# A change to a kernel

A Trainium2 kernel in raw Bass. Each change is traced through the code before it is run; then its result is given, and at the end why.

## The inputs

The reference program's inputs, by name, type and shape:

~~~text
x: float32 [2, 256, 512]
ctx_4096: float32 [2, 512, 512]
L0_attn_Wq: float32 [512, 4096]
L0_attn_bq: float32 [4096]
L0_attn_Wk: float32 [512, 4096]
L0_attn_bk: float32 [4096]
L0_attn_Wv: float32 [512, 4096]
L0_attn_bv: float32 [4096]
L0_attn_Wo: float32 [4096, 512]
L0_attn_bo: float32 [512]
L0_attn_gq: float32 [4096]
L0_attn_gk: float32 [4096]
L0_xattn_x1_scale: float32 [1]
L0_xattn_x1_zp: float32 [1]
L0_xattn_x2_scale: float32 [1]
L0_xattn_x2_zp: float32 [1]
L0_ffn_base_W: float32 [512, 512]
L0_ffn_base_b: float32 [512]
L0_ffn_router_W: float32 [15, 512]
L0_ffn_router_b: float32 [15]
L0_ffn_A: float32 [8, 16, 512]
L0_ffn_B: float32 [8, 512, 16]
L0_ffn_expert_map: int32 [15]
~~~

## The kernel

This version passes the check below. Parts that the changes do not touch are left out, as marked.

~~~python
from contextlib import ExitStack
import concourse.bass as bass
from concourse import mybir
F32 = mybir.dt.float32
F32R = mybir.dt.float32r
BF16 = mybir.dt.bfloat16
I32 = mybir.dt.int32
ALU = mybir.AluOpType
ACT = mybir.ActivationFunctionType
AX = mybir.AxisListType
P = 128
B, S, D = 2, 256, 512
T = B * S
NT = T // P
NC = D // P
SKV = 512
NH, DH = 32, 128
NP = NH // 2
# ... lines 19 to 21 left out
NE, RK, NR = 8, 16, 15
RA = P + NR + 1
EPS_LN, EPS_RMS = 1e-5, 1e-6
ROUND = 12582912.0
MID = 128.0
QMIN, QMAX = 0.0, 255.0
U1 = 2 * NH
def decoder_layer(nc, x, ctx_t, wk, wq, wv, wo, bk, bq, bv, bo, gk, gq, qscal, ra_w, base_b, router_b, bm_w,
                  expert_map, out):
    st = ExitStack()
    with st:
        def sem(name):
            return st.enter_context(nc.semaphore(name))
# ... lines 35 to 46 left out
        def here(name, shape, dt, at=None):
            return place(name, shape, dt, at)[0]
# ... lines 49 to 68 left out
        ident = here("ident", [P, P], F32)
        ident_b = here("ident_b", [P, P], BF16)
# ... lines 71 to 76 left out
        mhalf = here("mhalf", [P, NT], F32)
# ... lines 78 to 84 left out
        stats = here("stats", [P, NT, 6], F32)
        mv = here("mv", [P, NT, 2], F32)
        vare = here("vare", [P, NT], F32)
        rstd = here("rstd", [P, NT], F32)
        sc = here("sc", [P, 8], F32)
# ... lines 90 to 97 left out
        KS = T * 4
        x_res = here("x_res", [P, NT, D], F32, k_at)
        ctx_f = here("ctx_f", [P, B * NC, SKV], F32, k_at + 4 * KS)
        ctx_q = here("ctx_q", [P, B * NC, SKV], BF16, k_at + 12 * KS)
        ra_f = here("ra_f", [P, NC * RA], F32, k_at + 16 * KS)
        bm_f = here("bm_f", [P, D], F32, k_at + 18 * KS)
        bo_b = here("bo_b", [P, D], F32, k_at + 19 * KS)
        bb_b = here("bb_b", [P, D], F32, k_at + 20 * KS)
        rb_b = here("rb_b", [P, NR], F32, k_at + 21 * KS)
        em_i = here("em_i", [P, NR], I32, k_at + 21 * KS + 64)
        qs_b = here("qs_b", [P, 4], F32, k_at + 21 * KS + 128)
        xn = here("xn", [P, NT, D], F32, q_at)
        q1 = here("q1", [P, NT, D], BF16, q_at + 4 * KS)
        q1t = here("q1t", [P, NT, NC, P], BF16, q_at + 6 * KS)
        corr = here("corr", [P, B, SKV], F32, q_at + 8 * KS)
        hw = here("hw", [P, NT, P], F32, q_at + 10 * KS)
        ones_b = here("ones_b", [P, P], BF16, q_at + 11 * KS)
        small_at = q_at + 12 * KS
        emf = here("emf", [P, NR], F32, small_at)
        onehot = here("onehot", [P, NE, NR], F32, small_at + 128)
        logit = here("logit", [P, NT, NR], F32, small_at + 1024)
        pr = here("pr", [P, NT, NR], F32, small_at + 1536)
        top8 = here("top8", [P, NT, 8], F32, small_at + 2048)
        cut = here("cut", [P, NT, NR], F32, small_at + 2304)
# ... lines 122 to 128 stand in the diff
        ra_lo = here("ra_lo", [P, NC * RA], F32R, vl_at)
        bm_hi = here("bm_hi", [P, D], F32R, kh_at)
        bm_lo = here("bm_lo", [P, D], F32R, kl_at)
        hwt_hi = here("hwt_hi", [P, NT, P], F32R, qh_at)
        hwt_lo = here("hwt_lo", [P, NT, P], F32R, ql_at)
        acc = [bank(f"acc{t}", [P, D]) for t in range(NT)]
# ... lines 135 to 139 left out
        p_flat = [p_v[:].rearrange("p a b -> p (a b)"), p_s[:].rearrange("p a b -> p (a b)"),
# ... lines 141 to 151 left out
        w_hi_done = sem("w_hi_done")
        w_lo_dve = sem("w_lo_dve")
# ... lines 154 to 176 left out
        o_hi_done = sem("o_hi_done")
        o_lo_done = sem("o_lo_done")
        v_ready = sem("v_ready")
        v_hi_done = sem("v_hi_done")
        v_lo_done = sem("v_lo_done")
# ... lines 182 to 211 stand in the diff
        t_hwlo = sem("t_hwlo")
        t_y = sem("t_y")
        t_out = sem("t_out")
        def head(a, h):
            return a[:, bass.ds(h, 1), :].rearrange("p a t -> p (a t)")
# ... lines 217 to 224 left out
        def _(sp):
            for t in range(NT):
                sp.dma_start(xin[:, t, :], x[t]).then_inc(x_landed[t], 16)
            for r in range(4):
                sp.dma_start(raw[:, r, :], wk[r]).then_inc(w_landed[r], 16)
            for dst, src in ((bk_c, bk), (bq_c, bq), (bv_c, bv), (g_c, gk), (gq_c, gq)):
                sp.dma_start(dst[:], src).then_inc(const_landed, 16)
            def load_heads(w, i, before):
                for r in range(4):
                    sp.wait_ge(w_lo_dve, before + 4 * i + r - 3)
# ... lines 235 to 240 left out
            def load_wv(pair, c, n):
                sp.dma_start(raw[:, n, :], wv[bass.ds(2 * pair + c, 1)].rearrange("a p n -> (a p) n")
                             ).then_inc(w_landed[n], 16)
            def load_wo(h):
                sp.dma_start(raw[:, 1, :], wo[bass.ds(h, 1)].rearrange("a p n -> (a p) n")
                             ).then_inc(w_landed[1], 16)
            for n in range(4):
                sp.wait_ge(w_lo_dve, U1 - 3 + n if n < 2 else U1 + n - 1)
# ... lines 249 to 255 stand in the diff
                    if j % 2:
                        load_wo(2 * p + j // 2)
# ... lines 258 to 296 stand in the diff
                pe.wait_ge(t_lo, 1)
            hi = ra_hi[:].rearrange("p (c n) -> p c n", c=NC)
            lo = ra_lo[:].rearrange("p (c n) -> p c n", c=NC)
            tt = slice(t * P, (t + 1) * P)
            dst = acc[t][:, 0:RA]
            for c in range(NC):
                pe.matmul(dst, xnt_hi[:, c, tt], hi[:, c, :], start=(c == 0), stop=False)
                pe.matmul(dst, xnt_hi[:, c, tt], lo[:, c, :], start=False, stop=False)
                mm = pe.matmul(dst, xnt_lo[:, c, tt], hi[:, c, :], start=False, stop=(c == NC - 1))
            mm.then_inc(t_ra, 1)
        def base_out(pe, t):
# ... lines 308 to 314 stand in the diff
                for c in range(NC):
                    pe.matmul(dst, xnt_hi[:, c, tt], hi[:, c, :], start=(g == 0 and c == 0), stop=False,
                              skip_group_check=True)
                    pe.matmul(dst, xnt_hi[:, c, tt], lo[:, c, :], start=False, stop=False, skip_group_check=True)
                    pe.matmul(dst, xnt_lo[:, c, tt], hi[:, c, :], start=False, stop=False, skip_group_check=True)
        @block.tensor
        def _(pe):
            pe.wait_ge(consts_made, 1)
            for t in range(NT):
                pe.wait_ge(ln_done, t + 1)
                for c in range(NC):
                    mm = pe.transpose(acc[t][:, c * P:(c + 1) * P], xin[:, t, c * P:(c + 1) * P], ident[:])
                mm.then_inc(xt_ready, 1)
            def project(i, r, before):
# ... lines 329 to 334 left out
                for c in range(NC):
                    pe.matmul(acc[n][:], hi[:, c, :], xnt_hi[:, c, :], start=(c == 0), stop=False)
                    pe.matmul(acc[n][:], lo[:, c, :], xnt_hi[:, c, :], start=False, stop=False)
                    mm = pe.matmul(acc[n][:], hi[:, c, :], xnt_lo[:, c, :], start=False, stop=(c == NC - 1))
                mm.then_inc(proj_ready, 1)
            def sum_squares(sums, dst, n):
                pe.wait_ge(summed, n)
                for t in range(NT):
                    mm = pe.matmul(dst[:, t:t + 1], sums[:, t * P:(t + 1) * P], ones[:, 0:1],
# ... lines 344 to 362 left out
            def scores(h, b):
# ... lines 364 to 369 left out
                for a in range(2):
# ... lines 371 to 373 left out
                    mm = pe.matmul(p_s[:, a, :], q_hi[:, qa], k_lo[:, kb], start=False, stop=True)
                mm.then_inc(scores_ready, 1)
            def transpose_probs(s, b):
                pe.wait_ge(p_normed, s + 1)
                for m in range(2):
                    for a in range(2):
                        mm = pe.transpose(p_t[:, m, a * P:(a + 1) * P],
                                          probs[:, b, a, m * P:(m + 1) * P], ident[:])
                mm.then_inc(pt_ready, 1)
            def v_tile(pair, t, par, by, split):
# ... lines 384 to 390 left out
                for c in range(NC):
                    pe.matmul(p_v[:, t % 2, :], xnt_hi[:, c, tt], hi[:, c, :], start=(c == 0), stop=False)
                    pe.matmul(p_v[:, t % 2, :], xnt_hi[:, c, tt], lo[:, c, :], start=False, stop=False)
                    mm = pe.matmul(p_v[:, t % 2, :], xnt_lo[:, c, tt], hi[:, c, :], start=False,
                                   stop=(c == NC - 1))
                if t % 2:
                    mm.then_inc(v_ready, 1)
            def project_out(h, b, first, last):
                if b == 0:
                    pe.wait_ge(o_lo_done, h + 1)
                    pe.wait_ge(w_lo_pool, 2 * h + 2)
                for t in (2 * b, 2 * b + 1):
                    tt = slice(t * P, (t + 1) * P)
                    pe.matmul(acc[t][:], o_hi[:, tt], wo_hi[:], start=first, stop=False, skip_group_check=True)
# ... lines 405 to 411 stand in the diff
                pe.wait_ge(pt_lo_done, s + 1)
                for m in range(2):
                    cols = slice(hin * DH, (hin + 1) * DH)
                    vh, vl = v_hi[:, par, 2 * b + m, cols], v_lo[:, par, 2 * b + m, cols]
# ... lines 416 to 418 left out
                    mm = pe.matmul(dst, vh, pt_lo[:, m, :], start=False, stop=(m == 1))
                mm.then_inc(pv_done, 1)
            def pair(p, par, first=False, last=False):
                for j in range(4):
                    b = j % 2
                    h = 2 * p + j // 2
                    s = 2 * h + b
                    if not (last and j == 3):
                        scores(h + b, 1 - b)
                    transpose_probs(s, b)
                    if not last:
                        if first:
                            v_tile(p + 1, j, 1 - par, w_lo_dve, U1 + 4)
                        else:
# ... lines 433 to 438 stand in the diff
            v_tile(0, 0, 0, w_lo_dve, U1 + 2)
            v_tile(0, 1, 0, w_lo_dve, U1 + 2)
            scores(0, 0)
            sum_squares(acc_q, p_flat[2], U1)
            v_tile(0, 2, 0, w_lo_dve, U1 + 2)
            v_tile(0, 3, 0, w_lo_dve, U1 + 2)
            pe.wait_ge(ssq_out, 2)
            pair(0, 0, first=True)
            with pe.Fori(0, (NP - 2) // 2) as i:
# ... lines 448 to 488 stand in the diff
                pe.matmul(y, hwt_hi[:, t, :], bm_lo[:], start=False, stop=True, skip_group_check=True
                          ).then_inc(t_y, 1)
        @block.scalar
        def _(act):
            for t in range(NT):
                act.wait_ge(xt_ready, t + 1)
                act.copy(xnt_hi[:, :, t * P:(t + 1) * P], acc[t][:].rearrange("p (c n) -> p c n", c=NC)
                         ).then_inc(xt_hi, 1)
            def weights_hi(i, r, before, landed):
# ... lines 498 to 501 left out
                act.copy(w_hi[:, r % 2, 0:NC * DH], raw[:, r, :]).then_inc(w_hi_done, 1)
# ... lines 503 to 562 left out
            def pair(p, par, last=False):
                for j in range(4):
                    b = j % 2
                    h = 2 * p + j // 2
                    s = 2 * h + b
                    if b == 0 and not (isinstance(h, int) and h == 0):
                        act.wait_ge(pv_done, 2 * h)
                        act.activation(o_hi[:], p_o[:], ACT.Identity, bias=column(bv_c, h - 1)
                                       ).then_inc(o_hi_done, 1)
                    if b == 0 and not (last and j == 2):
                        act.wait_ge(scores_ready, 2 * h + 2)
                        split_k_hi(h + 1)
                        split_q_hi(h + 1)
                    act.wait_ge(pt_ready, s + 1)
                    act.copy(pt_hi[:], p_t[:]).then_inc(pt_hi_done, 1)
                    if not (last and j == 3):
                        exps(h + b, 1 - b)
                    if b == 1 and not last:
                        v_half_hi(p + 1, j // 2, 1 - par)
                    if b == 1:
                        act.wait_ge(w_landed[1], 16 * (NH // 2 + 3 + 2 * p + j // 2))
                        if not (isinstance(h, int) and h == 0):
                            act.wait_ge(wo_used, h)
# ... lines 586 to 591 stand in the diff
                pair(2 * i + 2, 0)
# ... lines 593 to 621 stand in the diff
            pool.memset(ident[:], 0.0).then_inc(made, 1)
            pool.memset(mhalf[:], -0.5).then_inc(made, 1)
            pool.memset(ones[:], 1.0).then_inc(made, 1)
            pool.memset(acc_k[:], 0.0).then_inc(made, 1)
            pool.memset(acc_q[:], 0.0).then_inc(made, 1)
            pool.wait_ge(made, 5)
# ... lines 628 to 634 left out
            pool.tensor_copy(ident_b[:], ident[:]).then_inc(consts_made, 1)
            def add_square(i, r, before, sums):
# ... lines 637 to 640 left out
                pool.tensor_tensor(sums[:], sums[:], square[:, r % 2, :], ALU.add).then_inc(summed, 1)
# ... lines 642 to 647 left out
            pool.tensor_tensor(rk_t[:], ssq[:], mhalf[:], ALU.pow).then_inc(rms_pow, 1)
# ... lines 649 to 653 left out
            def chunk_lo(dst, hi, slot, n):
                pool.wait_ge(w_hi_done, U1 + n + 1)
                pool.tensor_tensor(dst, raw[:, slot, :], hi, ALU.subtract).then_inc(w_lo_pool, 1)
# ... lines 657 to 659 left out
            def split_kq_lo(h):
                pool.wait_ge(kq_hi, 2 * h + 1)
                pool.tensor_tensor(k_lo[:], head(k_all, h), k_hi[:], ALU.subtract).then_inc(kq_lo, 1)
                pool.wait_ge(kq_hi, 2 * h + 2)
                pool.tensor_tensor(q_lo[:], head(q_all, h), q_hi[:], ALU.subtract).then_inc(kq_lo, 1)
            pool.wait_ge(ssq_out, 2)
            pool.tensor_tensor(rq_t[:], ssq[:], mhalf[:], ALU.pow).then_inc(rms_pow, 1)
            def pair(p, par, last=False):
                for j in range(4):
                    h = 2 * p + j // 2
                    if j % 2 == 0 and not (last and j == 2):
                        split_kq_lo(h + 1)
                    if j % 2:
# ... lines 673 to 692 stand in the diff
            def link(ins):
                nonlocal links
                links += 1
                ins.then_inc(chain, 1)
                dve.wait_ge(chain, links)
            def variance(src, t, ready):
                link(dve.bn_stats(stats[:, t, :], src))
                link(dve.bn_aggr(mv[:, t, :], stats[:, t, :]))
                dve.tensor_scalar(vare[:, t:t + 1], mv[:, t, 1:2], EPS_LN, None, ALU.add).then_inc(ready, 1)
            for t in range(NT):
                dve.wait_ge(x_landed[t], 16)
                variance(xin[:, t, :], t, ln_var)
                if t >= 1:
                    dve.wait_ge(gpow, t)
                    dve.tensor_scalar(xin[:, t - 1, :], xin[:, t - 1, :], mv[:, t - 1, 0:1], rstd[:, t - 1:t],
                                      ALU.subtract, ALU.mult).then_inc(ln_done, 1)
            dve.wait_ge(gpow, NT)
            dve.tensor_scalar(xin[:, NT - 1, :], xin[:, NT - 1, :], mv[:, NT - 1, 0:1], rstd[:, NT - 1:NT],
                              ALU.subtract, ALU.mult).then_inc(ln_done, 1)
            for t in range(NT):
                dve.wait_ge(xt_hi, t + 1)
                tt = slice(t * P, (t + 1) * P)
                dve.tensor_tensor(xnt_lo[:, :, tt], acc[t][:].rearrange("p (c n) -> p c n", c=NC),
                                  xnt_hi[:, :, tt], ALU.subtract).then_inc(xt_lo, 1)
# ... lines 717 to 760 left out
            def slot_norm(h, b):
                s = 2 * h + b
                dve.wait_ge(exp_done, 2 * s + 2)
                dve.reciprocal(rinv[:, b, :], rsum[:, b, :]).then_inc(rinv_done, 1)
# ... lines 765 to 768 left out
            def v_half_lo(pair, e, par):
                dve.wait_ge(v_hi_done, 2 * pair + e + 1)
                dve.tensor_tensor(v_lo[:, par, 2 * e:2 * e + 2, :], p_v[:], v_hi[:, par, 2 * e:2 * e + 2, :],
                                  ALU.subtract).then_inc(v_lo_done, 1)
            def out_lo(h):
                dve.wait_ge(o_hi_done, h + 1)
                dve.scalar_tensor_tensor(out=o_lo[:], in0=p_o[:], scalar=column(bv_c, h), in1=o_hi[:],
                                         op0=ALU.add, op1=ALU.subtract).then_inc(o_lo_done, 1)
# ... lines 777 to 782 left out
            dve.tensor_tensor(k_lo[:], k_all[:, 0, :], k_hi[:], ALU.subtract).then_inc(kq_lo, 1)
            dve.tensor_tensor(q_lo[:], q_all[:, 0, :], q_hi[:], ALU.subtract).then_inc(kq_lo, 1)
# ... lines 785 to 787 left out
            v_half_lo(0, 0, 0)
            mean_squares(p_flat[2], 2)
            first_pairs_lo(3)
            dve.wait_ge(rms_pow, 2)
# ... lines 792 to 798 stand in the diff
                    s = 2 * h + b
                    end = last and j == 3
                    if not end:
# ... lines 802 to 915 stand in the diff
    import numpy as np
    from concourse import bacc
    from concourse.bass_utils import run_bass_kernel_spmd
    a = {k: np.asarray(v) for k, v in inputs.items()}
    def per_head(w):
        return np.ascontiguousarray(w.reshape(NC, P, NH, DH).transpose(2, 1, 0, 3)).reshape(NH, P, NC * DH)
# ... lines 922 to 958 left out
~~~

## The check

Each version is built for the chip and then run in the instruction-level simulator with its race detector on. The run must end, and the outputs must be finite and agree with the reference within bounds. A version can fail by a data race, a semaphore race, a deadlock, NaN or inf, wrong values, a read of memory that it has not written, or a refusal by the build. The simulator fills memory that was never written with NaN and refuses most reads of bytes that still belong to an earlier tile.

## Change 1, to the kernel above

~~~diff
--- before.py
+++ after.py
@@ -122,7 +122,10 @@
         kept = here("kept", [P, NT, NR], F32, small_at + 2560)
         spread = here("spread", [P, NT, NE, NR], F32, small_at + 3072)
         gate = here("gate", [P, NT, NE], F32, small_at + 5120)
-        fsm = here("fsm", [P, NT, 4], F32, small_at + 5376)
+        fsm = here("fsm", [P, 3 * NT], F32, small_at + 5376)
+        cs = here("cs", [P, NT], F32, small_at + 5888)
+        cm = here("cm", [P, NT], F32, small_at + 5952)
+        cb = here("cb", [P, NT], F32, small_at + 6016)
         rsd = here("rsd", [P, NT], F32, small_at + 5632)
         qc = here("qc", [P, 8], F32, small_at + 5760)
         ra_hi = here("ra_hi", [P, NC * RA], F32R, vh_at)
@@ -182,30 +185,36 @@
         wo_used = sem("wo_used")
         tail_landed = [sem(f"tail_landed{n}") for n in range(8)]
         stored = sem("stored")
+        quarter = sem("quarter")
         chain = sem("chain")
-        t_xres = sem("t_xres")
+        xb_done = sem("xb_done")
+        t_acc = sem("t_acc")
+        t_ones = sem("t_ones")
         t_ctxq = sem("t_ctxq")
-        t_ones = sem("t_ones")
         t_col = sem("t_col")
         t_corr = sem("t_corr")
-        t_x1 = sem("t_x1")
         t_var = sem("t_var")
         t_pow = sem("t_pow")
+        t_coef = sem("t_coef")
         t_lin = sem("t_lin")
-        t_xn = sem("t_xn")
         t_q1 = sem("t_q1")
         t_q1t = sem("t_q1t")
         t_q1t_out = sem("t_q1t_out")
+        t_rsd = sem("t_rsd")
         t_qq = sem("t_qq")
+        t_tmp = sem("t_tmp")
         t_x2 = sem("t_x2")
+        t_xn = sem("t_xn")
+        t_xbb = sem("t_xbb")
         t_hi = sem("t_hi")
         t_lo = sem("t_lo")
         t_x3t = sem("t_x3t")
         t_x3hi = sem("t_x3hi")
         t_x3lo = sem("t_x3lo")
         t_ra = sem("t_ra")
-        t_nmax = sem("t_nmax")
+        t_sub = sem("t_sub")
         t_exp = sem("t_exp")
+        t_onehot = sem("t_onehot")
         t_hw = sem("t_hw")
         t_hwt = sem("t_hwt")
         t_hwhi = sem("t_hwhi")
@@ -249,7 +258,7 @@
                 load_wv(n // 2, n % 2, n % 2)
             def pair_loads(p):
                 for j in range(4):
-                    if isinstance(p, int) and j < 2:
+                    if isinstance(p, int) and p == 0 and j < 2:
                         sp.wait_ge(w_lo_dve, U1 + 3 + j)
                     else:
                         sp.wait_ge(w_lo_pool, 4 * p + j - 1)
@@ -258,39 +267,65 @@
                     else:
                         load_wv(p + 2, j // 2, 0)
             pair_loads(0)
-            with sp.Fori(1, 12) as p:
+            with sp.Fori(1, 11) as p:
                 pair_loads(p)
             sp.wait_ge(scores_ready, 2 * 22)
             sp.dma_start(qs_b[:], qscal.partition_broadcast(P)).then_inc(tail_landed[0], 16)
-            sp.dma_start(ctx_f[:], ctx_t).then_inc(tail_landed[1], 16)
+            half_ctx = B * NC // 2
+            sp.dma_start(ctx_f[:, 0:half_ctx, :], ctx_t[:, 0:half_ctx, :]).then_inc(tail_landed[1], 16)
+            pair_loads(11)
+            sp.dma_start(ctx_f[:, half_ctx:, :], ctx_t[:, half_ctx:, :]).then_inc(tail_landed[1], 16)
+            pair_loads(12)
             sp.dma_start(ra_f[:], ra_w).then_inc(tail_landed[2], 16)
             sp.dma_start(bo_b[:], bo.partition_broadcast(P)).then_inc(tail_landed[3], 16)
             for t in range(NT):
                 sp.dma_start(x_res[:, t, :], x[t]).then_inc(tail_landed[3], 16)
+            pair_loads(13)
             sp.dma_start(bm_f[:], bm_w).then_inc(tail_landed[4], 16)
             sp.dma_start(bb_b[:], base_b.partition_broadcast(P)).then_inc(tail_landed[5], 16)
             sp.dma_start(rb_b[:], router_b.partition_broadcast(P)).then_inc(tail_landed[6], 16)
             sp.dma_start(em_i[:], expert_map.partition_broadcast(P)).then_inc(tail_landed[7], 16)
-            with sp.Fori(12, NP) as p:
-                pair_loads(p)
+            pair_loads(14)
+            pair_loads(15)
             for t in range(NT):
                 sp.wait_ge(t_out, t + 1)
                 sp.dma_start(out[t], xn[:, t, :]).then_inc(stored, 16)
             sp.wait_ge(stored, 16 * NT)
+        def column_sums(pe, b):
+            pe.wait_ge(t_ctxq, 2 * (b + 1))
+            if b == 0:
+                pe.wait_ge(t_ones, 1)
+            else:
+                pe.wait_ge(t_corr, 1)
+            for c in range(NC):
+                mm = pe.matmul(p_flat[0], ones_b[:], ctx_q[:, b * NC + c, :], start=(c == 0), stop=(c == NC - 1))
+            mm.then_inc(t_col, 1)
+        def start_product(pe, t):
+            if t >= 2:
+                pe.wait_ge(t_tmp, t - 1)
+            pe.matmul(p_flat[t % 2], ident[:], corr[:, t // 2, :], start=True, stop=False)
+        def transpose_q1(pe, t):
+            pe.wait_ge(t_q1, t + 1)
+            if t >= 2:
+                pe.wait_ge(t_tmp, t - 1)
+            for c in range(NC):
+                mm = pe.transpose(p_flat[2 + t % 2].bitcast(BF16)[:, c * P:(c + 1) * P],
+                                  q1[:, t, c * P:(c + 1) * P], ident_b[:])
+            mm.then_inc(t_q1t, 1)
         def quant_product(pe, t):
-            b = t // 2
             pe.wait_ge(t_q1t_out, t + 1)
-            pe.wait_ge(t_x1, t + 1)
-            if t == 0:
-                pe.wait_ge(t_corr, 2)
             for c in range(NC):
-                pe.matmul(acc[t][:], q1t[:, t, c, :], ctx_q[:, b * NC + c, :], start=(c == 0), stop=(c == NC - 1))
-            if t >= 2:
-                pe.wait_ge(t_x2, t - 1)
+                pe.matmul(p_flat[t % 2], q1t[:, t, c, :], ctx_q[:, t // 2 * NC + c, :], start=False,
+                          stop=(c == NC - 1))
             for c in range(NC):
-                mm = pe.matmul(p_flat[t % 2][:, 0:1], q1t[:, t, c, :], ones_b[:, 0:1],
+                mm = pe.matmul(p_flat[2 + t % 2][:, 511:512], q1t[:, t, c, :], ones_b[:, 0:1],
                                start=(c == 0), stop=(c == NC - 1))
             mm.then_inc(t_qq, 1)
+        def transpose_x3(pe, t):
+            pe.wait_ge(t_xn, t + 1)
+            for c in range(NC):
+                mm = pe.transpose(acc[t][:, c * P:(c + 1) * P], xn[:, t, c * P:(c + 1) * P], ident[:])
+            mm.then_inc(t_x3t, 1)
         def low_rank(pe, t):
             pe.wait_ge(t_x3lo, t + 1)
             if t == 0:
@@ -308,7 +343,7 @@
             tt = slice(t * P, (t + 1) * P)
             if t == 0:
                 pe.wait_ge(w_lo_pool, NS)
-                pe.wait_ge(t_x2, NT)
+                pe.wait_ge(t_tmp, NT)
             for g in range(2):
                 hi, lo = pair_parts(g)
                 dst = p_flat[t][:, g * PW:(g + 1) * PW]
@@ -405,7 +440,9 @@
                     pe.matmul(acc[t][:], o_lo[:, tt], wo_hi[:], start=False, stop=False, skip_group_check=True)
                     mm = pe.matmul(acc[t][:], o_hi[:, tt], wo_lo[:], start=False, stop=last,
                                    skip_group_check=True)
-                if b == 1:
+                    if last:
+                        mm.then_inc(t_acc, 1)
+                if b == 1 and not last:
                     mm.then_inc(wo_used, 1)
             def probs_v(h, hin, b, par):
                 s = 2 * h + b
@@ -433,6 +470,12 @@
                             v_tile(p + 1, j, 1 - par, w_lo_pool, 4 * p - 1)
                     if not (first and j < 2):
                         project_out(h - 1, b, first=(first and j >= 2), last=False)
+                    if last:
+                        pe.wait_ge(xb_done, j + 1)
+                        pe.matmul(acc[j][:], ident[:], x_res[:, j, :], start=False, stop=False,
+                                  skip_group_check=True)
+                        if j == 3:
+                            column_sums(pe, 0)
                     if j == 0:
                         pe.wait_ge(v_lo_done, 2 * p + 2)
                     probs_v(h, j // 2, b, par)
@@ -448,41 +491,41 @@
                 pair(2 * i + 1, 1)
                 pair(2 * i + 2, 0)
             pair(NP - 1, 1, last=True)
+            column_sums(pe, 1)
             project_out(NH - 1, 0, False, True)
             project_out(NH - 1, 1, False, True)
-            pe.wait_ge(t_ones, 1)
-            for b in range(B):
-                pe.wait_ge(t_ctxq, 2 * (b + 1))
-                for c in range(NC):
-                    mm = pe.matmul(p_flat[b], ones_b[:], ctx_q[:, b * NC + c, :], start=(c == 0), stop=(c == NC - 1))
-                mm.then_inc(t_col, 1)
-            for t in range(NT):
-                pe.wait_ge(t_q1, t + 1)
-                if t >= 2:
-                    pe.wait_ge(t_q1t_out, t - 1)
-                for c in range(NC):
-                    mm = pe.transpose(p_flat[2 + t % 2].bitcast(BF16)[:, c * P:(c + 1) * P],
-                                      q1[:, t, c * P:(c + 1) * P], ident_b[:])
-                mm.then_inc(t_q1t, 1)
-                if t >= 1:
-                    quant_product(pe, t - 1)
-            quant_product(pe, NT - 1)
-            for t in range(NT):
-                pe.wait_ge(t_xn, NT + t + 1)
-                for c in range(NC):
-                    mm = pe.transpose(acc[t][:, c * P:(c + 1) * P], xn[:, t, c * P:(c + 1) * P], ident[:])
-                mm.then_inc(t_x3t, 1)
-                if t >= 1:
-                    low_rank(pe, t - 1)
-            low_rank(pe, NT - 1)
-            for t in range(NT):
-                base_out(pe, t)
-            for t in range(NT):
-                pe.wait_ge(t_hw, t + 1)
-                pe.transpose(acc[t][:, 0:P], hw[:, t, :], ident[:]).then_inc(t_hwt, 1)
+            pe.wait_ge(t_corr, 2)
+            start_product(pe, 0)
+            start_product(pe, 1)
+            transpose_q1(pe, 0)
+            transpose_q1(pe, 1)
+            quant_product(pe, 0)
+            quant_product(pe, 1)
+            transpose_q1(pe, 2)
+            start_product(pe, 2)
+            transpose_q1(pe, 3)
+            start_product(pe, 3)
+            quant_product(pe, 2)
+            quant_product(pe, 3)
+            transpose_x3(pe, 0)
+            transpose_x3(pe, 1)
+            low_rank(pe, 0)
+            base_out(pe, 0)
+            transpose_x3(pe, 2)
+            low_rank(pe, 1)
+            base_out(pe, 1)
+            transpose_x3(pe, 3)
+            low_rank(pe, 2)
+            low_rank(pe, 3)
+            base_out(pe, 2)
+            base_out(pe, 3)
+            pe.wait_ge(t_hw, 1)
+            for t in range(NT):
+                mm = pe.transpose(acc[0][:, t * P:(t + 1) * P], hw[:, t, :], ident[:])
+            mm.then_inc(t_hwt, 1)
             pe.wait_ge(t_lo, 2)
-            for t in range(NT):
-                pe.wait_ge(t_hwlo, t + 1)
+            pe.wait_ge(t_hwlo, 1)
+            for t in range(NT):
                 y = p_flat[t]
                 pe.matmul(y, hwt_hi[:, t, :], bm_hi[:], start=False, stop=False, skip_group_check=True)
                 pe.matmul(y, hwt_lo[:, t, :], bm_hi[:], start=False, stop=False, skip_group_check=True)
@@ -586,6 +629,9 @@
                         act.copy(wo_hi[:], raw[:, 1, :]).then_inc(w_hi_done, 1)
                     else:
                         pair_weights_hi(0, par, j // 2, 3 + 2 * p + j // 2)
+                    if last and j == 1:
+                        act.wait_ge(tail_landed[2], 16)
+                        act.copy(ra_hi[:], ra_f[:]).then_inc(t_hi, 1)
             pair(0, 0)
             with act.Fori(0, (NP - 2) // 2) as i:
                 pair(2 * i + 1, 1)
@@ -593,29 +639,61 @@
             pair(NP - 1, 1, last=True)
             act.wait_ge(pv_done, NS)
             act.activation(o_hi[:], p_o[:], ACT.Identity, bias=bv_c[:, NH - 1:NH]).then_inc(o_hi_done, 1)
-            act.wait_ge(tail_landed[2], 16)
-            act.copy(ra_hi[:], ra_f[:]).then_inc(t_hi, 1)
-            act.wait_ge(tail_landed[4], 16)
-            act.copy(bm_hi[:], bm_f[:]).then_inc(t_hi, 1)
-            for t in range(NT):
-                act.wait_ge(t_xn, t + 1)
-                act.activation(xn[:, t, :], xn[:, t, :], ACT.Identity, bias=qs_b[:, 1:2], scale=qc[:, 0:1]
+            def column_part(b):
+                act.wait_ge(t_col, b + 1)
+                act.activation(corr[:, b, :], p_flat[0], ACT.Identity, scale=qc[:, 3:4], bias=qc[:, 6:7]
+                               ).then_inc(t_corr, 1)
+            def linear(t):
+                act.wait_ge(t_coef, t // 2 + 1)
+                act.activation(xn[:, t, :], acc[t][:], ACT.Identity, scale=cs[:, t:t + 1], bias=cb[:, t:t + 1]
                                ).then_inc(t_lin, 1)
-            for t in range(NT):
+            def q1_out(t):
                 act.wait_ge(t_q1t, t + 1)
                 act.copy(q1t[:, t, :, :].rearrange("p c n -> p (c n)"), p_flat[2 + t % 2].bitcast(BF16)[:, 0:D]
                          ).then_inc(t_q1t_out, 1)
-            for t in range(NT):
+            def scaled(t):
+                act.wait_ge(t_qq, t + 1)
+                act.activation(rsd[:, t:t + 1], p_flat[2 + t % 2][:, 511:512], ACT.Copy, scale=qc[:, 5:6]
+                               ).then_inc(t_rsd, 1)
+                act.wait_ge(t_rsd, t + 1)
+                act.activation(xn[:, t, :], p_flat[t % 2], ACT.Identity, scale=qc[:, 2:3], bias=rsd[:, t:t + 1]
+                               ).then_inc(t_tmp, 1)
+            def normalise(t):
+                act.wait_ge(t_coef, 3 + t)
+                act.activation(xn[:, t, :], x_res[:, t, :], ACT.Identity, scale=rstd[:, t:t + 1],
+                               bias=cb[:, t:t + 1]).then_inc(t_xn, 1)
+            def x3_hi(t):
                 act.wait_ge(t_x3t, t + 1)
                 act.copy(xnt_hi[:, :, t * P:(t + 1) * P], acc[t][:].rearrange("p (c n) -> p c n", c=NC)
                          ).then_inc(t_x3hi, 1)
-            for t in range(NT):
-                act.wait_ge(t_nmax, t + 1)
-                act.activation(pr[:, t, :], logit[:, t, :], ACT.Exp, bias=fsm[:, t, 0:1], accum_out=fsm[:, t, 1:2]
-                               ).then_inc(t_exp, 1)
-            for t in range(NT):
-                act.wait_ge(t_hwt, t + 1)
-                act.copy(hwt_hi[:, t, :], acc[t][:, 0:P]).then_inc(t_hwhi, 1)
+            column_part(0)
+            column_part(1)
+            act.wait_ge(tail_landed[4], 16)
+            act.copy(bm_hi[:], bm_f[:]).then_inc(t_hi, 1)
+            for t in (0, 1):
+                linear(t)
+            for t in (0, 1):
+                q1_out(t)
+            for t in (2, 3):
+                linear(t)
+            for t in (0, 1):
+                scaled(t)
+            for t in (2, 3):
+                q1_out(t)
+            scaled(2)
+            normalise(0)
+            scaled(3)
+            normalise(1)
+            x3_hi(0)
+            normalise(2)
+            x3_hi(1)
+            normalise(3)
+            x3_hi(2)
+            x3_hi(3)
+            act.wait_ge(t_sub, 1)
+            act.activation(pr[:], logit[:], ACT.Exp).then_inc(t_exp, 1)
+            act.wait_ge(t_hwt, 1)
+            act.copy(hwt_hi[:].rearrange("p t n -> p (t n)"), acc[0][:]).then_inc(t_hwhi, 1)
         @block.gpsimd
         def _(pool):
             made = sem("made")
@@ -673,20 +751,37 @@
                         chunk_lo(wo_lo[:], wo_hi[:], 1, 4 + 4 * p + j)
                     else:
                         pair_chunk_lo(par, j // 2, 0, 4 + 4 * p + j)
+                    if last:
+                        if j == 0:
+                            pool.memset(ones_b[:], 1.0).then_inc(t_ones, 1)
+                            pool.wait_ge(tail_landed[3], 16 * (NT + 1))
+                        pool.tensor_tensor(x_res[:, j, :], x_res[:, j, :], bo_b[:], ALU.add).then_inc(xb_done, 1)
             pair(0, 0)
             with pool.Fori(0, (NP - 2) // 2) as i:
                 pair(2 * i + 1, 1)
                 pair(2 * i + 2, 0)
             pair(NP - 1, 1, last=True)
-            pool.memset(ones_b[:], 1.0).then_inc(t_ones, 1)
             pool.wait_ge(t_hi, 1)
             pool.tensor_tensor(ra_lo[:], ra_f[:], ra_hi[:], ALU.subtract).then_inc(t_lo, 1)
+            for g in range(2):
+                pool.wait_ge(t_var, g + 1)
+                pool.tensor_tensor(rstd[:, 2 * g:2 * g + 2], vare[:, 2 * g:2 * g + 2], mhalf[:, 0:2], ALU.pow
+                                   ).then_inc(t_pow, 1)
             pool.wait_ge(t_hi, 2)
             pool.tensor_tensor(bm_lo[:], bm_f[:], bm_hi[:], ALU.subtract).then_inc(t_lo, 1)
-            for t in range(2 * NT):
-                pool.wait_ge(t_var, t + 1)
-                pool.tensor_tensor(rstd[:, t % NT:t % NT + 1], vare[:, t % NT:t % NT + 1],
-                                   mhalf[:, 0:1], ALU.pow).then_inc(t_pow, 1)
+            pool.wait_ge(tail_landed[7], 16)
+            pool.tensor_copy(emf[:], em_i[:]).then_inc(made, 1)
+            pool.wait_ge(made, 6)
+            for e in range(NE):
+                ins = pool.tensor_scalar(onehot[:, e, :], emf[:], float(e), None, ALU.is_equal)
+            ins.then_inc(t_onehot, 1)
+            for t in range(NT):
+                pool.wait_ge(t_var, 3 + t)
+                pool.tensor_tensor(rstd[:, t:t + 1], vare[:, t:t + 1], mhalf[:, 0:1], ALU.pow).then_inc(t_pow, 1)
+            pool.wait_ge(tail_landed[5], 16)
+            for t in range(NT):
+                pool.wait_ge(t_xn, t + 1)
+                pool.tensor_tensor(x_res[:, t, :], x_res[:, t, :], bb_b[:], ALU.add).then_inc(t_xbb, 1)
         @block.vector
         def _(dve):
             links = 0
@@ -792,7 +887,7 @@
             slot_max(0, 0)
             v_half_lo(0, 1, 0)
             slot_norm(0, 0)
-            def pair(p, par, last=False, extra=None):
+            def pair(p, par, last=False):
                 for j in range(4):
                     b = j % 2
                     h = 2 * p + j // 2
@@ -802,114 +897,167 @@
                         slot_max(h + b, 1 - b)
                     if b == 0 and not (isinstance(h, int) and h == 0):
                         out_lo(h - 1)
+                    if last:
+                        quantise_ctx(j, 0)
                     dve.wait_ge(pt_hi_done, s + 1)
                     dve.tensor_tensor(pt_lo[:], p_t[:], pt_hi[:], ALU.subtract).then_inc(pt_lo_done, 1)
+                    if last:
+                        quantise_ctx(j, 1)
                     if not end:
                         slot_norm(h + b, 1 - b)
                     if b == 1 and not last:
                         v_half_lo(p + 1, j // 2, 1 - par)
-                    if extra:
-                        extra(j)
-            def quantise_ctx(j):
+                    if last:
+                        quantise_ctx(j, 2)
+            def quantise_ctx(j, step):
                 a = slice(2 * j, 2 * j + 2)
                 c = ctx_f[:, a, :]
-                link(dve.tensor_scalar(c, c, qc[:, 1:2], qs_b[:, 3:4], ALU.mult, ALU.add))
-                link(dve.tensor_scalar(c, c, QMIN, QMAX, ALU.max, ALU.min))
-                dve.tensor_scalar(ctx_q[:, a, :], c, ROUND, ROUND + MID, ALU.add, ALU.subtract).then_inc(t_ctxq, 1)
+                if step == 0:
+                    dve.tensor_scalar(c, c, qc[:, 1:2], qs_b[:, 3:4], ALU.mult, ALU.add).then_inc(quarter, 1)
+                elif step == 1:
+                    dve.wait_ge(quarter, 2 * j + 1)
+                    dve.tensor_scalar(c, c, QMIN, QMAX, ALU.max, ALU.min).then_inc(quarter, 1)
+                else:
+                    dve.wait_ge(quarter, 2 * j + 2)
+                    dve.tensor_scalar(ctx_q[:, a, :], c, ROUND, ROUND + MID, ALU.add, ALU.subtract
+                                      ).then_inc(t_ctxq, 1)
             pair(0, 0)
             with dve.Fori(0, (NP - 2) // 2) as i:
                 pair(2 * i + 1, 1)
                 pair(2 * i + 2, 0)
             dve.wait_ge(tail_landed[0], 16)
-            link(dve.reciprocal(qc[:, 0:1], qs_b[:, 0:1]))
-            link(dve.reciprocal(qc[:, 1:2], qs_b[:, 2:3]))
-            link(dve.tensor_tensor(qc[:, 2:3], qs_b[:, 0:1], qs_b[:, 2:3], ALU.mult))
-            link(dve.tensor_scalar(qc[:, 3:4], qs_b[:, 1:2], -1.0, MID, ALU.mult, ALU.add))
+            dve.reciprocal(qc[:, 0:1], qs_b[:, 0:1])
+            dve.reciprocal(qc[:, 1:2], qs_b[:, 2:3])
+            dve.tensor_tensor(qc[:, 2:3], qs_b[:, 0:1], qs_b[:, 2:3], ALU.mult)
+            dve.tensor_scalar(qc[:, 3:4], qs_b[:, 1:2], -1.0, MID, ALU.mult, ALU.add)
             link(dve.tensor_scalar(qc[:, 4:5], qs_b[:, 3:4], -1.0, MID, ALU.mult, ALU.add))
-            link(dve.tensor_scalar(qc[:, 5:7], qc[:, 3:5], qc[:, 2:3], None, ALU.mult))
-            dve.wait_ge(tail_landed[1], 16)
-            pair(NP - 1, 1, last=True, extra=quantise_ctx)
+            dve.tensor_tensor(qc[:, 5:6], qc[:, 4:5], qc[:, 2:3], ALU.mult)
+            link(dve.scalar_tensor_tensor(out=qc[:, 6:7], in0=qc[:, 4:5], scalar=float(D), in1=qc[:, 3:4],
+                                          op0=ALU.mult, op1=ALU.mult))
+            dve.wait_ge(tail_landed[1], 32)
+            pair(NP - 1, 1, last=True)
             out_lo(NH - 1)
-            dve.wait_ge(tail_landed[3], 16 * (NT + 1))
-            for t in range(NT):
-                link(dve.tensor_tensor(x_res[:, t, :], x_res[:, t, :], bo_b[:], ALU.add))
-            link(dve.tensor_scalar(sc[:, 0:1], qc[:, 4:5], float(D), None, ALU.mult))
-            for b in range(B):
-                dve.wait_ge(t_col, b + 1)
-                dve.tensor_scalar(corr[:, b, :], p_flat[b], sc[:, 0:1], qc[:, 5:6], ALU.add, ALU.mult
-                                  ).then_inc(t_corr, 1)
-            dve.wait_ge(wo_used, NH)
-            def normalise(t, n):
-                dve.wait_ge(t_pow, n)
-                dve.tensor_scalar(xn[:, t, :], x_res[:, t, :], mv[:, t, 0:1], rstd[:, t:t + 1],
-                                  ALU.subtract, ALU.mult).then_inc(t_xn, 1)
-            def quantise(t):
-                dve.wait_ge(t_lin, t + 1)
-                link(dve.tensor_scalar(xn[:, t, :], xn[:, t, :], QMIN, QMAX, ALU.max, ALU.min))
-                dve.tensor_scalar(q1[:, t, :], xn[:, t, :], ROUND, ROUND + MID, ALU.add, ALU.subtract
+            def later(ins):
+                nonlocal links
+                links += 1
+                ins.then_inc(chain, 1)
+                return links
+            def done(n):
+                dve.wait_ge(chain, n)
+            def pair_variance(g):
+                t0 = 2 * g
+                for t in (t0, t0 + 1):
+                    dve.wait_ge(t_acc, t + 1)
+                    n = later(dve.bn_stats(stats[:, t, :], acc[t][:]))
+                done(n - 1)
+                later(dve.bn_aggr(mv[:, t0, :], stats[:, t0, :]))
+                done(n)
+                done(later(dve.bn_aggr(mv[:, t0 + 1, :], stats[:, t0 + 1, :])))
+                dve.tensor_scalar(vare[:, t0:t0 + 2], mv[:, t0:t0 + 2, 1], EPS_LN, None, ALU.add
+                                  ).then_inc(t_var, 1)
+            def pair_coefficients(g):
+                a = slice(2 * g, 2 * g + 2)
+                dve.wait_ge(t_pow, g + 1)
+                link(dve.tensor_scalar(cs[:, a], rstd[:, a], qc[:, 0:1], None, ALU.mult))
+                link(dve.tensor_tensor(cm[:, a], mv[:, a, 0], cs[:, a], ALU.mult))
+                dve.tensor_scalar(cb[:, a], cm[:, a], -1.0, qs_b[:, 1:2], ALU.mult, ALU.add).then_inc(t_coef, 1)
+            def quantise(t0):
+                n = [0, 0]
+                for k in range(2):
+                    t = t0 + k
+                    dve.wait_ge(t_lin, t + 1)
+                    n[k] = later(dve.tensor_scalar(xn[:, t, :], xn[:, t, :], QMIN, QMAX, ALU.max, ALU.min))
+                    if k == 1:
+                        done(n[0])
+                        dve.tensor_scalar(q1[:, t0, :], xn[:, t0, :], ROUND, ROUND + MID, ALU.add, ALU.subtract
+                                          ).then_inc(t_q1, 1)
+                done(n[1])
+                dve.tensor_scalar(q1[:, t0 + 1, :], xn[:, t0 + 1, :], ROUND, ROUND + MID, ALU.add, ALU.subtract
                                   ).then_inc(t_q1, 1)
-            for t in range(NT):
-                dve.tensor_tensor(x_res[:, t, :], acc[t][:], x_res[:, t, :], ALU.add).then_inc(t_x1, 1)
-                dve.wait_ge(t_x1, t + 1)
-                variance(x_res[:, t, :], t, t_var)
-                if t >= 1:
-                    normalise(t - 1, t)
-                if t >= 2:
-                    quantise(t - 2)
-            normalise(NT - 1, NT)
-            quantise(NT - 2)
-            quantise(NT - 1)
-            for t in range(NT):
-                b = t // 2
-                dve.wait_ge(t_qq, t + 1)
-                link(dve.tensor_scalar(rsd[:, t:t + 1], p_flat[t % 2][:, 0:1], qc[:, 6:7], None, ALU.mult))
-                link(dve.scalar_tensor_tensor(out=xn[:, t, :], in0=acc[t][:],
-                                              scalar=qc[:, 2:3], in1=corr[:, b, :], op0=ALU.mult, op1=ALU.add))
-                dve.scalar_tensor_tensor(out=x_res[:, t, :], in0=xn[:, t, :], scalar=rsd[:, t:t + 1],
-                                         in1=x_res[:, t, :], op0=ALU.add, op1=ALU.add).then_inc(t_x2, 1)
+            def second_sum(t):
+                dve.wait_ge(t_tmp, t + 1)
+                dve.tensor_tensor(x_res[:, t, :], acc[t][:], xn[:, t, :], ALU.add).then_inc(t_x2, 1)
+            def stats3(t):
                 dve.wait_ge(t_x2, t + 1)
-                variance(x_res[:, t, :], t, t_var)
-                if t >= 1:
-                    normalise(t - 1, NT + t)
-            normalise(NT - 1, 2 * NT)
-            dve.wait_ge(tail_landed[5], 16)
-            dve.wait_ge(tail_landed[6], 16)
-            dve.wait_ge(tail_landed[7], 16)
-            link(dve.tensor_copy(emf[:], em_i[:]))
-            for e in range(NE):
-                link(dve.tensor_scalar(onehot[:, e, :], emf[:], float(e), None, ALU.is_equal))
-            for t in range(NT):
+                return later(dve.bn_stats(stats[:, t, :], x_res[:, t, :]))
+            def variance3(t, n):
+                done(n)
+                link(dve.bn_aggr(mv[:, t, :], stats[:, t, :]))
+                dve.tensor_scalar(vare[:, t:t + 1], mv[:, t, 1:2], EPS_LN, None, ALU.add).then_inc(t_var, 1)
+            def bias3(t):
+                dve.wait_ge(t_pow, 3 + t)
+                dve.scalar_tensor_tensor(out=cb[:, t:t + 1], in0=mv[:, t, 0:1], scalar=-1.0,
+                                         in1=rstd[:, t:t + 1], op0=ALU.mult, op1=ALU.mult).then_inc(t_coef, 1)
+            def x3_lo(t):
                 dve.wait_ge(t_x3hi, t + 1)
                 tt = slice(t * P, (t + 1) * P)
                 dve.tensor_tensor(xnt_lo[:, :, tt], acc[t][:].rearrange("p (c n) -> p c n", c=NC),
                                   xnt_hi[:, :, tt], ALU.subtract).then_inc(t_x3lo, 1)
-            for t in range(NT):
-                link(dve.tensor_tensor(x_res[:, t, :], x_res[:, t, :], bb_b[:], ALU.add))
+            pair_variance(0)
+            pair_variance(1)
+            pair_coefficients(0)
+            quantise(0)
+            pair_coefficients(1)
+            quantise(2)
+            second_sum(0)
+            n = stats3(0)
+            second_sum(1)
+            variance3(0, n)
+            n = stats3(1)
+            second_sum(2)
+            bias3(0)
+            variance3(1, n)
+            n = stats3(2)
+            second_sum(3)
+            bias3(1)
+            variance3(2, n)
+            n = stats3(3)
+            x3_lo(0)
+            bias3(2)
+            variance3(3, n)
+            x3_lo(1)
+            bias3(3)
+            x3_lo(2)
+            x3_lo(3)
+            dve.wait_ge(tail_landed[6], 16)
             for t in range(NT):
                 dve.wait_ge(t_ra, t + 1)
-                link(dve.tensor_tensor(logit[:, t, :], acc[t][:, P:P + NR], rb_b[:], ALU.add))
-                dve.tensor_reduce(fsm[:, t, 0:1], logit[:, t, :], AX.X, ALU.max, negate=True).then_inc(t_nmax, 1)
-            for t in range(NT):
-                dve.wait_ge(t_exp, t + 1)
-                link(dve.reciprocal(fsm[:, t, 2:3], fsm[:, t, 1:2]))
-                link(dve.tensor_scalar(pr[:, t, :], pr[:, t, :], fsm[:, t, 2:3], None, ALU.mult))
-                link(dve.max(out=top8[:, t, :], in_=pr[:, t, :]))
-                link(dve.match_replace(out=cut[:, t, :], in_to_replace=top8[:, t, :], in_values=pr[:, t, :],
-                                       imm_value=-1.0))
-                link(dve.scalar_tensor_tensor(out=kept[:, t, :], in0=cut[:, t, :], scalar=0.0, in1=pr[:, t, :],
-                                              op0=ALU.is_lt, op1=ALU.mult))
-                link(dve.tensor_tensor(spread[:, t, :, :], kept[:, t, :].unsqueeze(1).to_broadcast([P, NE, NR]),
-                                       onehot[:], ALU.mult))
-                link(dve.tensor_reduce(gate[:, t, :], spread[:, t, :, :], AX.X, ALU.add))
-                dve.scalar_tensor_tensor(out=hw[:, t, :].rearrange("p (e r) -> p e r", e=NE),
-                                         in0=acc[t][:, 0:P].rearrange("p (e r) -> p e r", e=NE), scalar=2.0,
-                                         in1=gate[:, t, :].unsqueeze(2).to_broadcast([P, NE, RK]),
-                                         op0=ALU.mult, op1=ALU.mult).then_inc(t_hw, 1)
-            for t in range(NT):
-                dve.wait_ge(t_hwhi, t + 1)
-                dve.tensor_tensor(hwt_lo[:, t, :], acc[t][:, 0:P], hwt_hi[:, t, :], ALU.subtract
-                                  ).then_inc(t_hwlo, 1)
-            for t in range(NT):
+                n = later(dve.tensor_tensor(logit[:, t, :], acc[t][:, P:P + NR], rb_b[:], ALU.add))
+            done(n)
+            def wide(a):
+                return a.unsqueeze(2).to_broadcast([P, NT, NR])
+            link(dve.tensor_reduce(fsm[:, 0:NT], logit[:], AX.X, ALU.max))
+            dve.tensor_tensor(logit[:], logit[:], wide(fsm[:, 0:NT]), ALU.subtract).then_inc(t_sub, 1)
+            dve.wait_ge(t_exp, 1)
+            link(dve.tensor_reduce(fsm[:, NT:2 * NT], pr[:], AX.X, ALU.add))
+            link(dve.reciprocal(fsm[:, 2 * NT:3 * NT], fsm[:, NT:2 * NT]))
+            link(dve.tensor_tensor(pr[:], pr[:], wide(fsm[:, 2 * NT:3 * NT]), ALU.mult))
+            for t in range(NT):
+                n = later(dve.max(out=top8[:, t, :], in_=pr[:, t, :]))
+            done(n)
+            for t in range(NT):
+                n = later(dve.match_replace(out=cut[:, t, :], in_to_replace=top8[:, t, :], in_values=pr[:, t, :],
+                                            imm_value=-1.0))
+            done(n)
+            link(dve.scalar_tensor_tensor(out=kept[:], in0=cut[:], scalar=0.0, in1=pr[:],
+                                          op0=ALU.is_lt, op1=ALU.mult))
+            dve.wait_ge(t_onehot, 1)
+            for t in range(NT):
+                n = later(dve.tensor_tensor(spread[:, t, :, :], kept[:, t, :].unsqueeze(1).to_broadcast([P, NE, NR]),
+                                            onehot[:], ALU.mult))
+            done(n)
+            link(dve.tensor_reduce(gate[:], spread[:], AX.X, ALU.add))
+            for t in range(NT):
+                ins = dve.scalar_tensor_tensor(out=hw[:, t, :].rearrange("p (e r) -> p e r", e=NE),
+                                               in0=acc[t][:, 0:P].rearrange("p (e r) -> p e r", e=NE), scalar=2.0,
+                                               in1=gate[:, t, :].unsqueeze(2).to_broadcast([P, NE, RK]),
+                                               op0=ALU.mult, op1=ALU.mult)
+            ins.then_inc(t_hw, 1)
+            dve.wait_ge(t_hwhi, 1)
+            dve.tensor_tensor(hwt_lo[:].rearrange("p t n -> p (t n)"), acc[0][:],
+                              hwt_hi[:].rearrange("p t n -> p (t n)"), ALU.subtract).then_inc(t_hwlo, 1)
+            for t in range(NT):
+                dve.wait_ge(t_xbb, t + 1)
                 dve.wait_ge(t_y, t + 1)
                 dve.tensor_tensor(xn[:, t, :], p_flat[t], x_res[:, t, :], ALU.add).then_inc(t_out, 1)
 def kernel(**inputs):
~~~

### Trace

1. Hunks in order.
- Tiles: `fsm` becomes [P,12]; `cs`, `cm`, `cb` are added at small_at+5888, 5952 and 6016. Semaphores are renamed or added.
- SP: `pair_loads` tests `p == 0`; pairs 11 to 15 are unrolled, with tail loads interleaved and ctx_f in two halves.
- PE: helpers for column sums, corr seed, q1 transposes and product; `t_acc` replaces the last `wo_used`; x_res joins acc by an identity matmul; the tail is reordered.
- ACT: ra_hi moves into the last pair; corr, linear, scaled and normalise are added.
- Pool: ones_b and x_res+bo_b move into the last pair; onehot and x_res+bb_b are added, and the pow loop is split.
- DVE: three-step ctx quantisation, shorter qc chain, batched router.

2. Space. fsm covers 5376..5424, rsd 5632..5648, qc 5760..5792, cs 5888..5904, cm 5952..5968, cb 6016..6032. None overlap. ones_b occupies a q head below 12, and everything from small_at lies in heads 12 to 14, dead by pair 15.

3. Does the SP wait for `scores_ready` 44, now before pair_loads(11), deadlock? Slot 43 is scored in pair 10 at j=2. It needs wo(20) and weights from pair_loads(10) at most, already issued. Its last load waits w_lo_pool 42, which pair 10 j=1 supplies. The overwritten k heads run to 21, and 44 increments cover slots 0..43. This closes. For p=11, j=0 the new test selects w_lo_pool 43, as the runtime-indexed loop did. Pairs 14 and 15 index wv at 32..35, the same indices as before; wv's extent is left out.

4. Partial DMA completion: tail_landed[1] has two DMAs and its wait is 32, the full total. tail_landed[3] has five and its wait is 80.

5. Last pair (p=15). PE j=0 waits xb_done 1; Pool supplies it after the chunk and tail_landed[3]. PE j=3 waits xb_done 4. Pool j=3 needs ACT's wo_hi for head 31, which waits wo_used 31. Heads 0..30 increment it, and head 30's b=1 increment is issued before this wait. ACT also needs pt_ready 64, from transpose_probs(63), earlier in j=3. No cycle. column_sums(0) waits t_ctxq 2, given by DVE at j=1, and t_ones 1 from Pool j=0. p_v's last readers precede v_lo_done 32, waited at j=0.

6. Does `act.copy(ra_hi[:], ra_f[:])` at j=1 hit live v_hi? The omitted declaration leaves the exact layout unseen, but reads use `v_hi[:, par, 2*b+m, cols]`. Four blocks of 256 fp32 make 4096 bytes per parity. ra_hi takes 4*144*4 = 2304 bytes from vh_at, parity 0. The last pair reads parity 1. Pair 14's reads precede the transpose behind pt_ready 62, which ACT has waited for; the Trainium skill states that matmuls complete in program order. Closed.

7. Accumulation. The identity matmul has start=False on acc[j], all groups long open, so the residual is added. Final project_out gives one t_acc per t, total 4. DVE reads acc[0] at 1 while PE writes another bank.

8. qc algebra. qc3 = 128-z1, qc4 = 128-z2, qc5 = qc4*qc2, qc6 = D*qc3*qc4. corr = colsum*qc3 + qc6 enters PSUM unscaled, is multiplied later by qc2, and rsd = rowsum*qc5. This equals the old sum. The first four qc writes carry no increment, but the fifth's is waited for; DVE is strict FIFO, so it covers them.

9. Product banks. start_product(0),(1) wait t_corr 2, so ACT has left p_flat[0]. quant_product(0) accumulates into bank 0 with start=False. Its row sum goes to word 511 of bank 2; the bf16 transpose ends at word 255. Its start clears the bank's bits, but the skill's PSUM page says data stay, and `t_q1t_out` shows the transpose has already been copied out. For t=2, transpose and seed wait t_tmp 1, after scaled(0) has read both banks; t=3 waits 2. No collision.

10. Tail cycle search. ACT scaled(2) precedes normalise(0); DVE second_sum(2) needs t_tmp 3 and precedes bias3(0), t_coef 3. scaled(3) follows normalise(0), and DVE second_sum(3) follows bias3(0). x3_lo(0) precedes bias3(2), needing x3_hi(0), after normalise(1), coefficient 4. x3_lo(1) likewise needs only normalise(2), coefficient 5. The last trip x3_lo(3) needs normalise(3), coefficient 6. Pool supplies t_pow 3..6 from t_var 3..6. All advance.

11. WAR checks. cb[t] is rewritten only after t_tmp, behind linear(t). Pool changes x_res[t] after t_xn t+1, behind stats3. acc[t] is overwritten by transpose_x3 after t_xn, behind second_sum. base_out waits t_tmp 4. The final xn write waits t_y, after transpose_x3.

12. Chain counts. In pair_variance, done(n-1), done(n) and the last done(n+2) match stats t0, stats t0+1 and the second aggregation. FIFO increments by DVE alone make each count exact. stats3's n is waited before its aggregation.

13. Router. Subtracting the row maximum, exp, and a separate sum equal the old softmax. fsm columns 0..3, 4..7, 8..11 fit. hwt transposes fill acc[0] columns 0..511 after t_hw, which follows all four hw reads. hwt_hi then hwt_lo read it in turn.

14. Is `pool.wait_ge(made, 6)` exact for emf? The printed increments are five memsets plus the emf copy, six in all. Seven lines after the first wait are left out; one builds ident, and if it also raised made, this wait would pass early and leave emf unordered. The deciding lines are left out. The printed count agrees.

15. Every traced dependency has a wait. The riskiest new access is emf to onehot on Pool, closed by made 6 on the printed count, with doubt from the omitted lines; next is the seeded PSUM product, closed by t_tmp. The forecast is a pass, with a data race as the main alternative.

Verdict before the run: it passes the check (chance of passing: 66 in 100).

### Result

The version passed the check.

## Why change 1 passed

A near version failed with a data race:

~~~text
RaceCondition: Single-core race (core 0)
WRITE(raw_65) without proper synchronization with prior op READ(raw_65) which is Activation instruction #464, but this WRITE is only synchronized with Activation instructions through #457. The current op is SDMA packets on HWDGE queue of SP (qSPDynamicHW) engines 0,1,2,3,4,5,6,7,8,9,10,11,12,13,14,15 (#123 on engine 0).
Prior Instruction I-2204 : ACT TensorCopy wait:S[w_landed0]>=R[Activation_tmp_2201] out=[dt.float32r@w_hi_67_set+512:[[2048, 128], [1, 512]]] in=[dt.float32@raw_65_set:[[2048, 128], [1, 512]]]  update:S[w_hi_done]++1
[cut]
~~~

From that version to this one:

~~~diff
--- before.py
+++ after.py
@@ -259,5 +259,5 @@
             def pair_loads(p):
                 for j in range(4):
-                    if isinstance(p, int) and j < 2:
+                    if isinstance(p, int) and p == 0 and j < 2:
                         sp.wait_ge(w_lo_dve, U1 + 3 + j)
                     else:
~~~

The easiest place to break was the reuse of `raw` when SP pairs leave the runtime loop. With a Python integer, `isinstance(p, int)` is true for pairs 11 to 15 as well as 0. The added `p == 0` keeps `sp.wait_ge(w_lo_pool, 4 * p + j - 1)` for them. For p=11, j=0 that is 43, supplied by Pool's chunk in pair 10, j=2, the previous user of slot 0. That chunk first waits `w_hi_done`, so the wait covers both ACT's copy out of `raw` and Pool's own read.

In the near version those loads waited for `w_lo_dve` 67 or 68, counts belonging to the opening chunks and long since met. Its message fits: an SP DMA writes `raw_65`, which ACT's copy #464 into `w_hi` reads, with order known only through #457. The input starts at the tensor's base, slot 0, and the copy waits `w_landed0`, so the load is a j=0 `load_wv`. Which pair it was the message does not say; 11, the first, is likely. The earlier kernel was protected because its pairs from 1 on had a loop register for `p`. The rule comes from the code's waits and the message.

On a chip. No chip run of this version is shown, and a pass in the simulator leaves that open.

The trace in hindsight. The forecast was right. Step 3 decided it: for p=11, j=0 the wait is 4*11+0-1 = 43, and pair 10, j=2 supplies 4*10+2+1 = 43. The step named the selected wait but not the reads of `raw` that it protects, and the last step ranked other places as riskiest. Step 14 rested on left-out lines: the pass makes an early `made` 6 unlikely in the simulator. Step 6 assumed a v_hi layout whose declaration is not printed, and the pass agrees with it; step 3 left wv's extent open, and no out-of-bounds read was reported.

To carry over. When iterations move out of a runtime loop into Python calls, re-evaluate every branch that tests for a Python integer. Check that each buffer refill still waits for the last readers of its own slot, not for a count met earlier.
